# A change to a kernel

A Trainium2 kernel in Tile for eight cores. Each change is traced through the code before it is run; then its result is given, and at the end why.

## The inputs

From the reference program:

~~~python
kernel_name = 'mk_decoder_postln_d1_seqx_r4_9b294b'
~~~

The reference program's inputs, by name, type and shape, before any split over the cores:

~~~text
x: bfloat16 [4, 512, 256]
ctx_1024: bfloat16 [4, 512, 256]
mask_Bx1x1xS2_ff0: bfloat16 [4, 1, 1, 512]
L0_attn_Wq: bfloat16 [256, 256]
L0_attn_bq: bfloat16 [256]
L0_attn_Wk: bfloat16 [256, 256]
L0_attn_bk: bfloat16 [256]
L0_attn_Wv: bfloat16 [256, 256]
L0_attn_bv: bfloat16 [256]
L0_attn_Wg: bfloat16 [256, 1]
L0_attn_bg: bfloat16 [1]
L0_xattn_Wq: bfloat16 [256, 256]
L0_xattn_bq: bfloat16 [256]
L0_xattn_Wk: bfloat16 [256, 256]
L0_xattn_bk: bfloat16 [256]
L0_xattn_Wv: bfloat16 [256, 256]
L0_xattn_bv: bfloat16 [256]
L0_xattn_Wo: bfloat16 [256, 256]
L0_xattn_bo: bfloat16 [256]
L0_ffn_clip_x: bfloat16 [1]
L0_ffn_clip_down: bfloat16 [1]
L0_ffn_w_gate: bfloat16 [704, 256]
L0_ffn_w_up: bfloat16 [704, 256]
L0_ffn_w_down: bfloat16 [256, 704]
~~~

## The kernel

This version passes the check below.

~~~python
from contextlib import ExitStack
import numpy as np
import ml_dtypes
import concourse.bass as bass
import concourse.tile as tile
from concourse import mybir
F32 = mybir.dt.float32
F16 = mybir.dt.float16
BF = mybir.dt.bfloat16
I32 = mybir.dt.int32
ACT = mybir.ActivationFunctionType
OP = mybir.AluOpType
AX = mybir.AxisListType
S = 512
D = 256
H = 16
NQ = 256
FF = 704
FR = 88
MAGIC = 12582912.0
LN510 = float(np.log(510.0))
GROUPS = [list(range(8))]
def input_shard_spec():
    allax = ("core_a", "core_b", "hbm")
    return {
        "x": (("core_a", "core_b"), None, None),
        "ctx_1024": (("core_a", "core_b"), None, None),
        "mask_Bx1x1xS2_ff0": (("core_a", "core_b"), None, None, None),
        "L0_ffn_w_gate": (allax, None),
        "L0_ffn_w_up": (allax, None),
        "L0_ffn_w_down": (allax, None),
    }
def kernel(tc, ins, outs):
    nc = tc.nc
    out_flat = outs[0].flatten_outer_dims() if hasattr(outs[0], "flatten_outer_dims") else outs[0][:, :, :].flatten_outer_dims()
    ident_np = np.zeros((128, 130), np.float32)
    ident_np[:, :128] = np.eye(128)
    par = (np.arange(128) // 16) % 2
    ident_np[:, 128], ident_np[:, 129] = 1 - par, par
    identb_d = nc.inline_tensor(ident_np.astype(ml_dtypes.bfloat16), name="ident_bf")
    dist = np.zeros((2, 128, 4, NQ), np.float32)
    for hf in range(2):
        j = np.arange(128)[:, None, None] + 128 * np.arange(4)[None, :, None]
        i = np.arange(NQ)[None, None, :] + hf * NQ
        dist[hf] = 2.0 - np.abs(i - j)
    dist_d = nc.inline_tensor(dist.reshape(2, 128, 4 * NQ).astype(np.float16), name="dist")
    E = mybir.EngineType
    with (
        tc.sbuf_pool(name="const", bufs=1) as cp,
        tc.sbuf_pool(name="work", bufs=2) as wp,
        tc.sbuf_pool(name="probs", bufs=14) as pp,
        tc.psum_pool(name="ps", bufs=2) as ps,
        ExitStack() as order,
    ):
        order.enter_context(tc.manual_schedule(engines={E.PE, E.Activation, E.DVE}))
        nc.scalar.preload_act_table_set("natural_log_exp_and_others")
        def ct(shape, dt, name):
            return cp.tile(shape, dt, name=name)
        gath_gu = ct([128, 4, 8, FR], BF, "gath_gu")
        gath_d = ct([128, 8, 6, 32], BF, "gath_d")
        mx_all1 = ct([1, 8], F32, "mx_all1")
        mx_all2 = ct([1, 8], F32, "mx_all2")
        fin = ct([128, 2, 8, 256], BF, "fin")
        xa = ct([128, 4, D], BF, "xa")
        nc.sync.dma_start(out=xa[:], in_=ins["x"][0].rearrange("(t p) d -> p t d", p=128))
        identm = ct([128, 130], BF, "identm")
        nc.scalar.dma_start(out=identm[:], in_=identb_d[:, :])
        identb = identm[:, 0:128]
        def load_w(name, eng):
            t = ct([128, 2, D], BF, name + "_raw")
            eng.dma_start(out=t[:], in_=ins[name][:, :].rearrange("(k p) n -> p k n", p=128))
            return t
        wq1 = load_w("L0_attn_Wq", nc.sync)
        bqr = ct([1, D], BF, "bqr")
        nc.scalar.dma_start(out=bqr[:], in_=ins["L0_attn_bq"][:].unsqueeze(0))
        wk1 = load_w("L0_attn_Wk", nc.sync)
        wgr = ct([1, D], BF, "wgr")
        nc.scalar.dma_start(out=wgr[:], in_=ins["L0_attn_Wg"][:, :].rearrange("p n -> n p"))
        bgr = ct([1, 1], BF, "bgr")
        nc.sync.dma_start(out=bgr[:], in_=ins["L0_attn_bg"][:].unsqueeze(0))
        wv1 = load_w("L0_attn_Wv", nc.scalar)
        dsti = ct([128, 4, NQ], F16, "dsti")
        half = nc.sync.partition_id() % 2
        nc.sync.dma_start(out=dsti[:].rearrange("p k q -> p (k q)"), in_=dist_d[bass.ds(half, 1), :, :].rearrange("a p n -> (a p) n"))
        ca = ct([128, 4, D], BF, "ca")
        nc.sync.dma_start(out=ca[:], in_=ins["ctx_1024"][0].rearrange("(t p) d -> p t d", p=128))
        wk2 = load_w("L0_xattn_Wk", nc.sync)
        wv2 = load_w("L0_xattn_Wv", nc.sync)
        wq2 = load_w("L0_xattn_Wq", nc.sync)
        wo2 = load_w("L0_xattn_Wo", nc.sync)
        bv1b = ct([128, D], BF, "bv1b")
        nc.gpsimd.dma_start(out=bv1b[:], in_=ins["L0_attn_bv"][:].unsqueeze(0).broadcast_to([128, D]))
        rows2 = ct([2, D], BF, "rows2")
        nc.gpsimd.dma_start(out=rows2[0:1, :], in_=ins["L0_xattn_bq"][:].unsqueeze(0))
        nc.gpsimd.dma_start(out=rows2[1:2, :], in_=ins["L0_xattn_bv"][:].unsqueeze(0))
        mrow = ct([128, 4], BF, "mrow")
        nc.gpsimd.dma_start(
            out=mrow[:], in_=ins["mask_Bx1x1xS2_ff0"][0, 0, 0, :].rearrange("(k p) -> p k", p=128), allow_slow_non_contiguous=True
        )
        bob = ct([128, D], BF, "bob")
        nc.gpsimd.dma_start(out=bob[:], in_=ins["L0_xattn_bo"][:].unsqueeze(0).broadcast_to([128, D]))
        wg_g = ct([FR, D], BF, "wgate_raw")
        nc.sync.dma_start(out=wg_g[:], in_=ins["L0_ffn_w_gate"][:, :])
        wu_g = ct([FR, D], BF, "wup_raw")
        nc.sync.dma_start(out=wu_g[:], in_=ins["L0_ffn_w_up"][:, :])
        wd_g = ct([32, FF], BF, "wdown_raw")
        nc.sync.dma_start(out=wd_g[:], in_=ins["L0_ffn_w_down"][:, :])
        bcol = ct([128, 2], BF, "bcol")
        nc.gpsimd.dma_start(out=bcol[:, 0:1], in_=ins["L0_ffn_clip_x"][:].unsqueeze(0).broadcast_to([128, 1]))
        nc.gpsimd.dma_start(out=bcol[:, 1:2], in_=ins["L0_ffn_clip_down"][:].unsqueeze(0).broadcast_to([128, 1]))
        warm_b = ct([128, 512], BF, "warm_b")
        nc.vector.memset(warm_b[:].bitcast(I32), 0)
        pe_off = (nc.tensor.partition_id() % 2) * NQ
        def warm(n, tag="m"):
            p = ps.tile([128, 512], F32, name="warm_ps", tag=tag)
            for _ in range(n):
                nc.tensor.matmul(p[:], lhsT=warm_b[:, 0:128], rhs=warm_b[:], start=True, stop=True)
        warm(3)
        pool_off = (nc.gpsimd.partition_id() % 2) * 2
        dve_t = (nc.vector.partition_id() % 2) * 2
        ones_row = ct([1, 128], F32, "ones_row")
        nc.vector.memset(ones_row[:], 1.0)
        ones_rb = ct([1, 128], BF, "ones_rb")
        nc.vector.memset(ones_rb[:], 1.0)
        eps_t = ct([128, 1], F32, "eps_t")
        nc.vector.memset(eps_t[:], 1e-5)
        eps = eps_t[:]
        v1 = ct([128, 4, H, 17], BF, "v1")
        nc.vector.memset(v1[:, :, :, 16], 1.0)
        v2 = ct([128, 4, H, 17], BF, "v2")
        mx2 = ct([128, 4], F32, "mx2")
        nc.vector.memset(mx2[:], 0.0)
        magic_t = ct([128, 1], F32, "magic_t")
        nc.vector.memset(magic_t[:], 1536.0)
        dsend = ct([128, 6, 32], BF, "dsend")
        nc.vector.memset(dsend[:].bitcast(I32), 0)
        identf = ct([128, 130], F32, "identf")
        nc.vector.tensor_copy(out=identf[:], in_=identm[:])
        even, odd = identf[:, 128:129], identf[:, 129:130]
        def psm(name, tag="m"):
            return ps.tile([128, 512], F32, name=name, tag=tag)
        def copy(eng, out, in_):
            if eng is nc.scalar:
                nc.scalar.copy(out=out, in_=in_)
            else:
                eng.tensor_copy(out=out, in_=in_)
        def transpose_half(src, dstT, th, tag, eng, name):
            p = ps.tile([128, 2, 2, 128], BF, name=name + "_ps", tag=tag)
            for t in range(2):
                for k in range(2):
                    nc.tensor.transpose(p[:, k, t, :], src[:, 2 * th + t, k * 128 : (k + 1) * 128], identb)
            copy(eng, dstT[:, :, th * 256 : (th + 1) * 256], p[:].rearrange("p k t n -> p k (t n)"))
        def proj_K(dst, w, srcT, g, eng, tag="m", halves=False):
            if halves:
                for hf in range(2):
                    c = slice(hf * 256, (hf + 1) * 256)
                    p = psm("k_ps", tag)
                    for k in range(2):
                        nc.tensor.matmul(p[:, 0:256], lhsT=w[:, k, g * 128 : (g + 1) * 128], rhs=srcT[:, k, c], start=(k == 0), stop=(k == 1))
                    copy(eng, dst[:, g, c], p[:, 0:256])
                return
            p = psm("k_ps", tag)
            for k in range(2):
                nc.tensor.matmul(p[:], lhsT=w[:, k, g * 128 : (g + 1) * 128], rhs=srcT[:, k, :], start=(k == 0), stop=(k == 1))
            copy(eng, dst[:, g, :], p[:])
        def proj_V(dst, w, srcT, tp, kscale=None, eng=None):
            p = psm("v_ps")
            for t in range(2):
                for k in range(2):
                    nc.tensor.matmul(
                        p[:, t * D : (t + 1) * D], lhsT=srcT[:, k, (2 * tp + t) * 128 : (2 * tp + t + 1) * 128], rhs=w[:, k, :], start=(k == 0), stop=(k == 1)
                    )
            if kscale is None:
                copy(eng, dst[:, 2 * tp : 2 * tp + 2, :, 0:16].rearrange("p t h d -> p (t h) d"), p[:].rearrange("p (a d) -> p a d", d=16))
            else:
                for t in range(2):
                    nc.vector.tensor_scalar(
                        out=dst[:, 2 * tp + t, :, 0:16], in0=p[:, t * D : (t + 1) * D].rearrange("p (h d) -> p h d", d=16),
                        scalar1=kscale[:, 2 * tp + t : 2 * tp + t + 1], scalar2=None, op0=OP.mult,
                    )
        def col_of_row(row, n, name, tag="o"):
            p = ps.tile([128, 2, n], F32, name=name, tag=tag)
            for k in range(2):
                nc.tensor.matmul(p[:, k, :], lhsT=row[:, k * 128 : (k + 1) * 128], rhs=identb[0:n, 0:n], start=True, stop=True)
            return p
        def q_bias(pcols, name):
            t = ct([128, 2, 2], F32, name)
            nc.vector.tensor_scalar(out=t[:, 0, :], in0=pcols, scalar1=even, scalar2=None, op0=OP.mult)
            nc.vector.tensor_scalar(out=t[:, 1, :], in0=pcols, scalar1=odd, scalar2=None, op0=OP.mult)
            return t
        xT = ct([128, 2, S], BF, "xT")
        k1T = ct([128, 2, S], BF, "k1T")
        q1x = ct([128, 2, 2, NQ], BF, "q1x")
        transpose_half(xa, xT, 0, "o", nc.scalar, "xT")
        transpose_half(xa, xT, 1, "o", nc.vector, "xT")
        def q1_mm(g):
            p = psm("q1_ps")
            for k in range(2):
                nc.tensor.matmul(p[:, 0:NQ], lhsT=wq1[:, k, g * 128 : (g + 1) * 128], rhs=xT[:, k, bass.ds(pe_off, NQ)], start=(k == 0), stop=(k == 1))
            return p
        wgc = ct([128, 2], BF, "wgc")
        pbw = ps.tile([128, 2, 2], F32, name="bw_ps", tag="m")
        for n, row in enumerate((bqr, wgr)):
            for k in range(2):
                nc.tensor.matmul(pbw[:, n, k : k + 1], lhsT=row[:, k * 128 : (k + 1) * 128], rhs=identb[0:1, 0:1], start=True, stop=True)
        nc.vector.tensor_copy(out=wgc[:], in_=pbw[:, 1, :])
        qb1 = q_bias(pbw[:, 0, :], "qb1")
        def q1_evac0(t, pq):
            q = slice(t * 128, (t + 1) * 128)
            nc.vector.tensor_scalar(out=q1x[:, 0, 0, q], in0=pq[:, q], scalar1=even, scalar2=qb1[:, 0, 0:1], op0=OP.mult, op1=OP.add)
            nc.vector.tensor_scalar(out=q1x[:, 0, 1, q], in0=pq[:, q], scalar1=odd, scalar2=qb1[:, 1, 0:1], op0=OP.mult, op1=OP.add)
        class Att:
            def __init__(self, kT, qx, v, t, name):
                self.kT, self.qx, self.v, self.t, self.name = kT, qx, v, t, name
                self.O = None
                self.sc, self.P = {}, {}
            def scores(self, i):
                g, pq2, kh = i // 4, (i // 2) % 2, i % 2
                sc = ps.tile([128, 2, 2, 2, 128], F32, name=self.name + "_S", tag="s")
                for kt in range(2):
                    for a in range(2):
                        r = slice(32 * (2 * pq2 + a), 32 * (2 * pq2 + a) + 32)
                        nc.tensor.matmul(
                            sc[:, a, :, kt, :],
                            lhsT=self.kT[r, g, (2 * kh + kt) * 128 : (2 * kh + kt + 1) * 128],
                            rhs=self.qx[r, g, :, self.t * 128 : (self.t + 1) * 128],
                            start=True,
                            stop=True,
                        )
                self.sc[i] = sc
            def exp(self, i):
                P = pp.tile([128, 4, 2, 128], BF, name=self.name + "_P", tag="P")
                nc.scalar.activation(
                    out=P[:].rearrange("p h k q -> p (h k q)"), in_=self.sc.pop(i)[:].rearrange("p a b k q -> p (a b k q)"), func=ACT.Exp, scale=0.25
                )
                self.P[i] = P
            def mul(self, i, eng):
                P, kh = self.P[i], i % 2
                eng.tensor_tensor(
                    out=P[:].rearrange("p h k q -> p h (k q)"),
                    in0=P[:].rearrange("p h k q -> p h (k q)"),
                    in1=pen[:, self.t, 2 * kh : 2 * kh + 2, :].rearrange("p k q -> p (k q)").unsqueeze(1).broadcast_to([128, 4, 256]),
                    op=OP.mult,
                )
            def av(self, pair):
                if self.O is None:
                    self.O = ps.tile([128, H, 17], F32, name=self.name + "_O", tag="o")
                Ps = (self.P.pop(2 * pair), self.P.pop(2 * pair + 1))
                for hh in range(4):
                    h = 4 * pair + hh
                    for kt in range(4):
                        nc.tensor.matmul(self.O[:, h, :], lhsT=Ps[kt // 2][:, hh, kt % 2, :], rhs=self.v[:, kt, h, :], start=(kt == 0), stop=(kt == 3))
        xb = ct([128, 2, D], F32, "xb")
        x1 = ct([128, 2, D], F32, "x1")
        x1b = ct([128, 2, D], BF, "x1b")
        x1r = ct([128, 2, D], F32, "x1r")
        x1T = ct([128, 2, NQ], BF, "x1T")
        q2x = ct([128, 2, 2, NQ], BF, "q2x")
        cbias = ct([128, D], F32, "cbias")
        cT_all = ct([128, 2, S], BF, "cT_all")
        k2T = ct([128, 2, S], BF, "k2T")
        pen = ct([128, 2, 4, 128], BF, "pen")
        x2 = ct([128, 2, D], F32, "x2")
        x2b = ct([128, 2, D], BF, "x2b")
        x2T = ct([128, 2, NQ], BF, "x2T")
        mx1 = ct([128, 2], F32, "mx1")
        A = [Att(k1T, q1x, v1, 0, "s0"), Att(k1T, q1x, v1, 1, "s1"), Att(k2T, q2x, v2, 0, "c0"), Att(k2T, q2x, v2, 1, "c1")]
        def ln_stats(r, mv=None):
            st = wp.tile([128, 6], F32, name="st")
            nc.vector.bn_stats(out=st[:], in_=r)
            mv = mv or wp.tile([128, 2], F32, name="mv")
            nc.vector.bn_aggr(out=mv[:], in_=st[:])
            return mv
        def ln_rstd(mv, y=None):
            y = y or wp.tile([128, 2], F32, name="y")
            nc.scalar.activation(out=y[:, 0:1], in_=mv[:, 1:2], func=ACT.Ln, bias=eps, scale=1.0)
            nc.scalar.activation(out=y[:, 1:2], in_=y[:, 0:1], func=ACT.Exp, scale=-0.5)
            return mv[:, 0:1], y[:, 1:2]
        def ln_apply(eng, o, r, mean, rstd):
            eng.tensor_scalar(out=o, in0=r, scalar1=mean, scalar2=rstd, op0=OP.subtract, op1=OP.mult)
        rcall = ct([128, 4, H], F32, "rcall")
        def normalize(n, out, lo=0, hi=H):
            O, rc = A[n].O, rcall[:, n, :]
            nc.vector.reciprocal(rc[:, lo:hi], O[:, lo:hi, 16])
            nc.vector.tensor_tensor(
                out=out.rearrange("p (h d) -> p h d", d=16)[:, lo:hi, :], in0=O[:, lo:hi, 0:16],
                in1=rc[:, lo:hi].unsqueeze(2).broadcast_to([128, hi - lo, 16]), op=OP.mult,
            )
        class PostSelf:
            def __init__(self, t):
                self.t = t
            def a(self, safe=None):
                self.r = wp.tile([128, D], F32, name="r1")
                if safe is None:
                    normalize(self.t, self.r[:])
                    safe = self.r[:]
                nc.vector.tensor_tensor(out=self.r[:], in0=safe, in1=xb[:, self.t, :], op=OP.add)
                self.mv = ln_stats(self.r[:])
            def b(self):
                self.mr = ln_rstd(self.mv)
            def c(self, eng=nc.gpsimd):
                t = self.t
                ln_apply(nc.vector, x1b[:, t, :], self.r[:], *self.mr)
                ln_apply(eng, x1[:, t, :], self.r[:], *self.mr)
            def resid(self, eng=nc.gpsimd):
                eng.tensor_tensor(out=x1r[:, self.t, :], in0=x1[:, self.t, :], in1=cbias[:], op=OP.add)
            def d(self):
                t = self.t
                p = ps.tile([128, 2, 128], BF, name="x1T_ps", tag="m")
                for k in range(2):
                    nc.tensor.transpose(p[:, k, :], x1b[:, t, k * 128 : (k + 1) * 128], identb)
                nc.vector.tensor_copy(out=x1T[:, :, t * 128 : (t + 1) * 128], in_=p[:])
            def e(self):
                t = self.t
                p = ps.tile([128, 2, 128], F32, name="q2_ps", tag="m")
                for g in range(2):
                    for k in range(2):
                        nc.tensor.matmul(
                            p[:, g, :], lhsT=wq2[:, k, g * 128 : (g + 1) * 128], rhs=x1T[:, k, t * 128 : (t + 1) * 128], start=(k == 0), stop=(k == 1)
                        )
                for b, m in enumerate((even, odd)):
                    nc.vector.scalar_tensor_tensor(
                        out=q2x[:, :, b, t * 128 : (t + 1) * 128], in0=p[:], scalar=m, in1=qb2[:, b, :].unsqueeze(2).broadcast_to([128, 2, 128]),
                        op0=OP.mult, op1=OP.add,
                    )
        class PostCross:
            def __init__(self, t):
                self.t = t
                self.cn = ct([128, D], BF, "cn%d" % t)
                self.cT = ct([128, 2, 128], BF, "cTn%d" % t)
                self.r = ct([128, D], F32, "r2_%d" % t)
                self.mvt = ct([128, 2], F32, "mv2_%d" % t)
                self.y = ct([128, 2], F32, "y2_%d" % t)
            def a(self, lo=0, hi=H):
                normalize(2 + self.t, self.cn[:], lo, hi)
            def b(self, k):
                p = ps.tile([128, 128], BF, name="cT_ps", tag="m")
                nc.tensor.transpose(p[:], self.cn[:, k * 128 : (k + 1) * 128], identb)
                nc.vector.tensor_copy(out=self.cT[:, k, :], in_=p[:])
            def c(self, mid=None):
                p = psm("wo_ps")
                for k in range(2):
                    nc.tensor.matmul(p[:, 0:D], lhsT=self.cT[:, k, :], rhs=wo2[:, k, :], start=(k == 0), stop=(k == 1))
                nc.vector.tensor_tensor(out=self.r[:], in0=p[:, 0:D], in1=x1r[:, self.t, :], op=OP.add)
                if mid:
                    mid()
                self.mv = ln_stats(self.r[:], self.mvt)
            def d(self):
                self.mr = ln_rstd(self.mv, self.y)
            def e(self):
                t = self.t
                ln_apply(nc.vector, x2[:, t, :], self.r[:], *self.mr)
                nc.vector.tensor_reduce(out=mx1[:, t : t + 1], in_=x2[:, t, :], axis=AX.X, op=OP.max, apply_absolute_value=True)
            def e2(self):
                t = self.t
                ln_apply(nc.vector, x2b[:, t, :], self.r[:], *self.mr)
            def f(self):
                t = self.t
                p = ps.tile([128, 2, 128], BF, name="x2T_ps", tag="m")
                for k in range(2):
                    nc.tensor.transpose(p[:, k, :], x2b[:, t, k * 128 : (k + 1) * 128], identb)
                nc.scalar.copy(out=x2T[:, :, t * 128 : (t + 1) * 128], in_=p[:])
        PS, PC = [PostSelf(0), PostSelf(1)], [PostCross(0), PostCross(1)]
        ac = ct([128, 4], F32, "ac")
        uc = ct([128, 4], F32, "uc")
        zc = ct([128, 4], F32, "zc")
        zj1 = ct([128, 4], F32, "zj1")
        wc = ct([128, 2], F32, "wc")
        uo = ct([128, 2], F32, "uo")
        ur = ct([128, NQ], F32, "ur")
        wr = ct([128, NQ], F32, "wr")
        zr = ct([128, NQ], F32, "zr")
        ub = ct([128, NQ], BF, "ub")
        zb = ct([128, NQ], BF, "zb")
        pA = ct([128, 4, NQ], BF, "pA")
        pB = ct([128, 4, NQ], BF, "pB")
        scs = [ct([128, 4, 128], F32, "pen_sc%d" % t) for t in range(2)]
        scb = [ct([128, 4, 128], BF, "pen_scb%d" % t) for t in range(2)]
        bgc = ct([128, 1], F32, "bgc")
        pbg = ps.tile([128, 1], F32, name="bg_ps", tag="o")
        nc.tensor.matmul(pbg[:], lhsT=ones_rb[:], rhs=bgr[:], start=True, stop=True)
        nc.vector.tensor_copy(out=bgc[:], in_=pbg[:])
        def gate_cols():
            p = ps.tile([128, 4], F32, name="ac_ps", tag="o")
            for t in range(4):
                for k in range(2):
                    nc.tensor.matmul(p[:, t : t + 1], lhsT=xT[:, k, t * 128 : (t + 1) * 128], rhs=wgc[:, k : k + 1], start=(k == 0), stop=(k == 1))
            nc.vector.tensor_scalar(out=ac[:], in0=p[:], scalar1=bgc[:], scalar2=60.0, op0=OP.add, op1=OP.min)
        def gate_u():
            nc.scalar.activation(out=ac[:], in_=ac[:], func=ACT.Exp)
            nc.vector.tensor_scalar(out=ac[:], in0=ac[:], scalar1=1.0, scalar2=None, op0=OP.add)
            nc.vector.reciprocal(uo[:], ac[:, bass.ds(dve_t, 2)])
            nc.vector.reciprocal(uc[:], ac[:])
            nc.vector.tensor_scalar(out=zc[:], in0=uc[:], scalar1=-1.0, scalar2=1.0, op0=OP.mult, op1=OP.add)
            nc.vector.tensor_scalar(out=zj1[:], in0=zc[:], scalar1=1.0, scalar2=None, op0=OP.add)
        def gate_w():
            nc.scalar.activation(out=wc[:], in_=uo[:], func=ACT.Exp, scale=LN510)
        def gate_urow():
            p = ps.tile([128, 2, 128], F32, name="u_ps", tag="m")
            for t in range(2):
                nc.tensor.matmul(p[:, t, :], lhsT=uo[:, t : t + 1].broadcast_to([128, 128]), rhs=identf[:, 0:128], start=True, stop=True)
            nc.vector.tensor_copy(out=ur[:], in_=p[:].rearrange("p t q -> p (t q)"))
            nc.vector.tensor_scalar(out=zr[:], in0=ur[:], scalar1=-1.0, scalar2=1.0, op0=OP.mult, op1=OP.add)
        def gate_wrow():
            p = ps.tile([128, 2, 128], F32, name="w_ps", tag="o")
            for t in range(2):
                nc.tensor.matmul(p[:, t, :], lhsT=wc[:, t : t + 1].broadcast_to([128, 128]), rhs=identf[:, 0:128], start=True, stop=True)
            nc.vector.tensor_copy(out=wr[:], in_=p[:].rearrange("p t q -> p (t q)"))
            for t in range(2):
                q = slice(t * 128, (t + 1) * 128)
                nc.gpsimd.tensor_tensor(out=scs[t][:], in0=dsti[:, :, q], in1=wr[:, q].unsqueeze(1).broadcast_to([128, 4, 128]), op=OP.add)
            nc.vector.tensor_copy(out=ub[:], in_=ur[:])
            nc.vector.tensor_copy(out=zb[:], in_=zr[:])
        def pen_relu():
            for kt in range(4):
                nc.vector.tensor_scalar(out=pA[:, kt, :], in0=ur[:], scalar1=zc[:, kt : kt + 1], scalar2=0.0, op0=OP.subtract, op1=OP.max)
                nc.vector.tensor_scalar(out=pB[:, kt, :], in0=zr[:], scalar1=zj1[:, kt : kt + 1], scalar2=-1.0, op0=OP.subtract, op1=OP.max)
        def pen_scope(t):
            nc.vector.tensor_scalar(out=scb[t][:], in0=scs[t][:], scalar1=1.0, scalar2=1e-32, op0=OP.min, op1=OP.max)
        def pen_mul(t, eng):
            q = slice(t * 128, (t + 1) * 128)
            eng.tensor_tensor(out=pA[:, :, q], in0=pA[:, :, q], in1=ub[:, q].unsqueeze(1).broadcast_to([128, 4, 128]), op=OP.mult)
            eng.tensor_tensor(out=pB[:, :, q], in0=pB[:, :, q], in1=zb[:, q].unsqueeze(1).broadcast_to([128, 4, 128]), op=OP.mult)
            eng.tensor_tensor(out=pA[:, :, q], in0=pA[:, :, q], in1=pB[:, :, q], op=OP.subtract)
            eng.tensor_tensor(out=pA[:, :, q], in0=pA[:, :, q], in1=scb[t][:], op=OP.mult)
        def pen_fin(t):
            q = slice(t * 128, (t + 1) * 128)
            nc.vector.tensor_scalar(out=pen[:, t, :, :], in0=pA[:, :, q], scalar1=1e-32, scalar2=None, op0=OP.max)
        def quant_w(raw, npart, ncol, name):
            am = wp.tile([npart, 1], F32, name=name + "_am")
            nc.vector.tensor_reduce(out=am[:], in_=raw[:], axis=AX.X, op=OP.max, apply_absolute_value=True)
            scl = wp.tile([npart, 1], F32, name=name + "_s")
            nc.vector.tensor_scalar(out=scl[:], in0=am[:], scalar1=1.0 / 127.0, scalar2=None, op0=OP.mult)
            inv = wp.tile([npart, 1], F32, name=name + "_i")
            nc.vector.reciprocal(inv[:], scl[:])
            t1 = wp.tile([npart, ncol], F32, name=name + "_t")
            nc.gpsimd.tensor_scalar(out=t1[:], in0=raw[:], scalar1=inv[:], scalar2=MAGIC, op0=OP.mult, op1=OP.add)
            return t1, scl
        def quant_w2(state, npart, ncol, name):
            t1, scl = state
            nc.vector.tensor_scalar(out=t1[:], in0=t1[:], scalar1=MAGIC + 127.0, scalar2=MAGIC - 128.0, op0=OP.min, op1=OP.max)
            q = wp.tile([npart, ncol], BF, name=name + "_q")
            nc.gpsimd.tensor_scalar(out=q[:], in0=t1[:], scalar1=-MAGIC, scalar2=scl[:], op0=OP.add, op1=OP.mult)
            return q
        gsend = ct([128, 4, FR], BF, "gsend")
        Q = {}
        WS = [(wg_g, FR, D, "qg"), (wu_g, FR, D, "qu"), (wd_g, 32, FF, "qd")]
        def w_quant(n):
            Q[n] = quant_w(*WS[n])
        def w_quant2(n):
            Q[n] = quant_w2(Q[n], *WS[n][1:])
        def w_send():
            p = ps.tile([128, 4, FR], BF, name="wT_ps", tag="m")
            for n in range(2):
                for k in range(2):
                    nc.tensor.transpose(p[:, 2 * n + k, :], Q[n][:, k * 128 : (k + 1) * 128], identb[0:FR, 0:FR])
            nc.vector.tensor_copy(out=gsend[:], in_=p[:])
            p = ps.tile([128, 6, 32], BF, name="dT_ps", tag="m")
            for t in range(6):
                w = 128 if t < 5 else 64
                nc.tensor.transpose(p[0:w, t, :], Q[2][:, 128 * t : 128 * t + w], identb[0:32, 0:32])
            nc.vector.tensor_copy(out=dsend[:, 0:5, :], in_=p[:, 0:5, :])
            nc.vector.tensor_copy(out=dsend[0:64, 5, :], in_=p[0:64, 5, :])
            with tc.collective(replica_groups=GROUPS, shared_outs=[gath_gu[:], gath_d[:]], sems=2, stream="w") as cc:
                s0, s1 = cc.sems
                inc = cc.remote_dma_broadcast_einops(gath_gu[:], gsend[:], remote_sem=s0, repeat="R p a c -> S p a R c")
                inc1 = cc.remote_dma_broadcast_einops(gath_d[:], dsend[:], remote_sem=s1, repeat="R p a c -> S p R a c")
                cc.wait_inc(s0, inc, acquire=[gath_gu[:]])
                cc.wait_inc(s1, inc1, acquire=[gath_d[:]])
        cl = ct([128, 2], F32, "cl")
        def clip_factors_a():
            nc.vector.tensor_scalar(out=cl[:], in0=bcol[:], scalar1=-1.0, scalar2=60.0, op0=OP.mult, op1=OP.min)
        def clip_factors_b():
            nc.scalar.activation(out=cl[:], in_=cl[:], func=ACT.Exp)
            nc.vector.tensor_scalar(out=cl[:], in0=cl[:], scalar1=127.0, scalar2=127.0, op0=OP.mult, op1=OP.add)
            nc.vector.reciprocal(cl[:], cl[:])
        emask = ct([128, 4], F32, "emask")
        bv2b = ct([128, 2, 128], BF, "bv2b")
        def cross_bias_a():
            p = col_of_row(rows2, 2, "b2_ps", tag="m")
            qb = q_bias(p[:, :, 0], "qb2")
            nc.vector.tensor_copy(out=bv2b[:], in_=p[:, :, 1:2].broadcast_to([128, 2, 128]))
            return qb
        def cross_bias_b():
            p = psm("cb_ps")
            for k in range(2):
                nc.tensor.matmul(p[:, 0:D], lhsT=bv2b[:, k, :], rhs=wo2[:, k, :], start=(k == 0), stop=(k == 1))
            nc.vector.tensor_tensor(out=cbias[:], in0=p[:, 0:D], in1=bob[:], op=OP.add)
        def q1_evac():
            p = q1_mm(1)
            nc.scalar.activation(out=q1x[:, 1, 0, :], in_=p[:, 0:NQ], func=ACT.Identity, bias=qb1[:, 0, 1:2], scale=even)
            nc.scalar.activation(out=q1x[:, 1, 1, :], in_=p[:, 0:NQ], func=ACT.Identity, bias=qb1[:, 1, 1:2], scale=odd)
        def unit(n):
            A[n // 8].scores(n % 8)
            A[n // 8].exp(n % 8)
        def mul(n, eng=None):
            A[n // 8].mul(n % 8, eng or nc.vector)
        def av(m):
            A[m // 4].av(m % 4)
        cnt = ct([128, 4], F32, "cnt")
        flag_i = ct([1, 1], I32, "flag_i")
        ones_col = ct([128, 1], F32, "ones_col")
        nc.vector.memset(ones_col[:], 1.0)
        rcf = rcall[:].rearrange("p n h -> p (n h)")
        def count(lo, hi, i, init):
            ok = wp.tile([128, 64], BF, name="cnt_ok")
            nc.vector.tensor_scalar(
                out=ok[:, lo:hi], in0=rcf[:, lo:hi], scalar1=1e-30, scalar2=init, op0=OP.is_ge, op1=OP.add, accum_out=cnt[:, i : i + 1]
            )
            nc.vector.tensor_scalar(
                out=ok[:, lo:hi], in0=rcf[:, lo:hi], scalar1=1e25, scalar2=cnt[:, i : i + 1], op0=OP.is_le, op1=OP.add, accum_out=cnt[:, i + 1 : i + 2]
            )
        def flag_mm():
            p = ps.tile([1, 1], F32, name="flag_ps", tag="o")
            nc.tensor.matmul(p[:], lhsT=ones_col[:], rhs=cnt[:, 3:4], start=True, stop=True)
            return p
        def flag_copy(p):
            nc.vector.tensor_copy(out=flag_i[:], in_=p[:])
        on = ct([128, 4, 128], F32, "safe_on")
        def safe_att(kT, qx, v, bias):
            with tc.For_i(0, 4) as i:
                t, g = i // 2, i % 2
                kg = wp.tile([128, S], BF, name="safe_k")
                nc.vector.tensor_copy(out=kg[:].unsqueeze(1), in_=kT[:, bass.ds(g, 1), :])
                qg = wp.tile([128, 2, 128], BF, name="safe_q")
                vg = wp.tile([128, 4, 8, 17], BF, name="safe_v")
                for b in range(2):
                    nc.vector.tensor_copy(out=qg[:, b, :].unsqueeze(1), in_=qx[:, bass.ds(g, 1), b, bass.ds(t * 128, 128)])
                nc.vector.tensor_copy(out=vg[:], in_=v[:, :, bass.ds(g * 8, 8), :])
                O = ps.tile([128, 8, 17], F32, name="safe_O", tag="o")
                for p in range(4):
                    r = slice(32 * p, 32 * p + 32)
                    sc = ps.tile([128, 2, S], F32, name="safe_S", tag="s")
                    for b in range(2):
                        nc.tensor.matmul(
                            sc[:, b, :], lhsT=qg[r, b, :], rhs=kg[r, :], start=True, stop=True
                        )
                    T = wp.tile([128, 2, S], F32, name="safe_T")
                    nc.vector.scalar_tensor_tensor(out=T[:], in0=sc[:], scalar=0.25, in1=bias(t).broadcast_to([128, 2, S]), op0=OP.mult, op1=OP.add)
                    m = wp.tile([128, 2], F32, name="safe_m")
                    nc.vector.tensor_reduce(out=m[:], in_=T[:], axis=AX.X, op=OP.max)
                    nc.vector.tensor_tensor(out=T[:], in0=T[:], in1=m[:].unsqueeze(2).broadcast_to([128, 2, S]), op=OP.subtract)
                    P = wp.tile([128, 2, S], BF, name="safe_P")
                    nc.scalar.activation(out=P[:].rearrange("p b k -> p (b k)"), in_=T[:].rearrange("p b k -> p (b k)"), func=ACT.Exp)
                    pt = ps.tile([128, 2, 4, 128], BF, name="safe_PT", tag="m")
                    for b in range(2):
                        for k in range(4):
                            nc.tensor.transpose(pt[:, b, k, :], P[:, b, k * 128 : (k + 1) * 128], identb)
                    PT = wp.tile([128, 2, 4, 128], BF, name="safe_PTs")
                    nc.scalar.copy(out=PT[:].rearrange("p b k q -> p (b k q)"), in_=pt[:].rearrange("p b k q -> p (b k q)"))
                    for b in range(2):
                        for k in range(4):
                            nc.tensor.matmul(
                                O[:, 2 * p + b, :], lhsT=PT[:, b, k, :], rhs=vg[:, k, 2 * p + b, :], start=(k == 0), stop=(k == 3)
                            )
                rc = wp.tile([128, 8], F32, name="safe_rc")
                nc.vector.reciprocal(rc[:], O[:, :, 16])
                nc.vector.tensor_tensor(
                    out=on[:, bass.ds(i, 1), :].rearrange("p a (h d) -> p (a h) d", d=16), in0=O[:, :, 0:16],
                    in1=rc[:].unsqueeze(2).broadcast_to([128, 8, 16]), op=OP.mult,
                )
        lpen = ct([128, 2, S], F32, "lpen")
        lmask = ct([128, S], F32, "lmask")
        v2s = ct([128, 4, H, 17], BF, "v2s")
        def safe_path():
            for t in range(2):
                p = ps.tile([128, 4, 128], BF, name="lp_ps", tag="m")
                for k in range(4):
                    nc.tensor.transpose(p[:, k, :], pen[:, t, k, :], identb)
                nc.scalar.activation(out=lpen[:, t, :], in_=p[:].rearrange("p k q -> p (k q)"), func=ACT.Ln, scale=float(2.0**53))
            p = psm("lm_ps")
            for k in range(4):
                nc.tensor.matmul(p[:, k * 128 : (k + 1) * 128], lhsT=mrow[:, k : k + 1].broadcast_to([128, 128]), rhs=identb, start=True, stop=True)
            nc.vector.tensor_scalar(out=lmask[:], in0=p[:], scalar1=-1e9, scalar2=None, op0=OP.mult)
            nc.vector.memset(v2s[:, :, :, 16], 1.0)
            proj_V(v2s, wv2, cT_all, 0, eng=nc.scalar)
            proj_V(v2s, wv2, cT_all, 1, eng=nc.scalar)
            safe_att(k1T, q1x, v1, lambda t: lpen[:, bass.ds(t, 1), :])
            for t in range(2):
                PS[t].a(on[:, 2 * t : 2 * t + 2, :].rearrange("p a n -> p (a n)"))
                PS[t].b()
                PS[t].c(nc.vector)
                PS[t].d()
                PS[t].e()
                PS[t].resid(nc.vector)
            safe_att(k2T, q2x, v2s, lambda t: lmask[:].unsqueeze(1))
            for t in range(2):
                nc.vector.tensor_copy(out=PC[t].cn[:], in_=on[:, 2 * t : 2 * t + 2, :].rearrange("p a n -> p (a n)"))
                PC[t].b(0)
                PC[t].b(1)
                PC[t].c()
                PC[t].d()
                if t == 0:
                    PC[0].e()
                    PC[0].e2()
                    PC[0].f()
        def ctxT(th, eng):
            transpose_half(ca, cT_all, th, "m", eng, "cT")
        def S_(n):
            A[n // 8].scores(n % 8)
        def X_(n):
            A[n // 8].exp(n % 8)
        gate_cols()
        pq = q1_mm(0)
        gate_u()
        gate_w()
        q1_evac0(0, pq)
        proj_K(k1T, wk1, xT, 0, nc.scalar, halves=True)
        S_(0)
        S_(1)
        X_(0)
        q1_evac0(1, pq)
        gate_urow()
        gate_wrow()
        S_(2)
        X_(1)
        pen_relu()
        X_(2)
        S_(3)
        X_(3)
        proj_K(k1T, wk1, xT, 1, nc.scalar)
        q1_evac()
        S_(4)
        S_(5)
        nc.gpsimd.tensor_tensor(out=xb[:], in0=xa[:, bass.ds(pool_off, 2), :], in1=bv1b[:].unsqueeze(1).broadcast_to([128, 2, D]), op=OP.add)
        X_(4)
        pen_scope(0)
        pen_mul(0, nc.vector)
        pen_fin(0)
        X_(5)
        S_(6)
        order.close()
        order.enter_context(tc.manual_schedule(engines={E.Activation, E.DVE}))
        proj_V(v1, wv1, xT, 0, eng=nc.scalar)
        S_(7)
        X_(6)
        proj_V(v1, wv1, xT, 1, eng=nc.scalar)
        X_(7)
        mul(0)
        mul(1)
        pen_scope(1)
        pen_mul(1, nc.gpsimd)
        S_(8)
        ctxT(0, nc.scalar)
        mul(2)
        mul(3)
        S_(9)
        X_(8)
        av(0)
        mul(4)
        mul(5)
        ctxT(1, nc.scalar)
        av(1)
        S_(10)
        X_(9)
        mul(6)
        mul(7)
        av(2)
        av(3)
        S_(11)
        X_(10)
        pen_fin(1)
        mul(9, nc.gpsimd)
        PS[0].a()
        X_(11)
        S_(12)
        proj_K(k2T, wk2, cT_all, 0, nc.scalar)
        S_(13)
        X_(12)
        qb2 = cross_bias_a()
        mul(8)
        PS[0].b()
        PS[0].c()
        X_(13)
        S_(14)
        mul(10)
        mul(11, nc.gpsimd)
        PS[0].d()
        X_(14)
        S_(15)
        proj_K(k2T, wk2, cT_all, 1, nc.scalar)
        mul(12)
        mul(13, nc.gpsimd)
        PS[0].e()
        X_(15)
        nc.scalar.activation(out=emask[:], in_=mrow[:], func=ACT.Exp, scale=-1e9)
        mul(14)
        S_(16)
        S_(17)
        mul(15)
        av(4)
        av(5)
        X_(16)
        av(6)
        av(7)
        proj_V(v2, wv2, cT_all, 0, emask)
        S_(18)
        X_(17)
        nc.vector.tensor_copy(out=v2[:, :, :, 16], in_=emask[:].unsqueeze(2).broadcast_to([128, 4, H]))
        PS[1].a()
        S_(19)
        X_(18)
        S_(20)
        proj_V(v2, wv2, cT_all, 1, emask)
        w_quant(0)
        X_(19)
        PS[1].b()
        PS[1].c()
        S_(21)
        X_(20)
        w_quant(1)
        PS[1].d()
        S_(22)
        X_(21)
        PS[1].e()
        S_(23)
        X_(22)
        av(8)
        w_quant2(0)
        w_quant(2)
        w_quant2(1)
        S_(24)
        X_(23)
        av(9)
        cross_bias_b()
        PS[0].resid()
        PS[1].resid()
        S_(25)
        X_(24)
        av(10)
        w_quant2(2)
        clip_factors_a()
        S_(26)
        X_(25)
        clip_factors_b()
        av(11)
        S_(27)
        X_(26)
        PC[0].a()
        S_(28)
        X_(27)
        PC[0].b(0)
        PC[0].b(1)
        av(12)
        PC[0].c()
        count(0, 48, 0, 0.0)
        S_(29)
        X_(28)
        w_send()
        av(13)
        S_(30)
        X_(29)
        PC[0].d()
        PC[0].e()
        PC[0].e2()
        S_(31)
        X_(30)
        order.close()
        order.enter_context(tc.manual_schedule(engines={E.PE, E.Activation, E.DVE}))
        PC[1].a(0, 8)
        X_(31)
        av(14)
        PC[1].b(0)
        PC[1].a(8, 12)
        PC[0].f()
        av(15)
        PC[1].a(12, 16)
        PC[1].b(1)
        count(48, 64, 2, cnt[:, 1:2])
        PC[1].c(lambda: flag_copy(flag_mm()))
        PC[1].d()
        good = nc.values_load(flag_i[:], min_val=0, max_val=16384)
        with tc.If(good < 16384):
            safe_path()
        PC[1].e()
        def global_max(cols, dst, stream, which, mid):
            n = len(cols)
            p = ps.tile([1, n, 128], F32, name="gm_ps", tag="m")
            for i, c in enumerate(cols):
                nc.tensor.transpose(p[:, i, :], c, identf[:, 0:128])
            ms = ct([1, 1], F32, "gm_s" + str(which))
            nc.vector.tensor_reduce(out=ms[:], in_=p[:], axis=AX.XY, op=OP.max)
            msc = ct([1, 1], F32, "gm_c" + str(which))
            nc.vector.tensor_tensor(out=msc[:], in0=ms[:], in1=cl[0:1, which : which + 1], op=OP.mult)
            with tc.collective(replica_groups=GROUPS, shared_outs=[dst[:]], sems=1, stream=stream) as cc:
                (sem,) = cc.sems
                inc = cc.remote_dma_broadcast_einops(dst[:], msc[:], remote_sem=sem, repeat="R p f -> S p (R f)")
                cc.wait_inc(sem, inc, acquire=[dst[:]])
            mid()
            p = ps.tile([128, 8], F32, name="gb_ps", tag="m")
            nc.tensor.matmul(p[:], lhsT=ones_row[:], rhs=dst[:], start=True, stop=True)
            scl = ct([128, 1], F32, "gscl" + str(which))
            nc.vector.tensor_reduce(out=scl[:], in_=p[:], axis=AX.X, op=OP.max)
            inv = ct([128, 1], F32, "ginv" + str(which))
            nc.vector.reciprocal(inv[:], scl[:])
            return scl, inv
        def mid1():
            warm(3, "s")
            PC[1].e2()
            PC[1].f()
            nc.scalar.preload_act_table_set("silu_and_others")
            warm(3, "s")
        sx, ix = global_max([mx1[:, 0:1], mx1[:, 1:2]], mx_all1, "m1", 0, mid1)
        warm(4, "s")
        xt = ct([128, 2, NQ], F16, "xq_t")
        xqT = ct([128, 2, NQ], BF, "xqT")
        nc.scalar.activation(out=xt[:, 1, :], in_=x2T[:, 1, :], func=ACT.Identity, bias=magic_t[:], scale=ix[:])
        nc.vector.tensor_scalar(out=xt[:, 0, :], in0=x2T[:, 0, :], scalar1=ix[:], scalar2=1536.0, op0=OP.mult, op1=OP.add)
        nc.vector.tensor_scalar(out=xt[:], in0=xt[:], scalar1=1663.0, scalar2=1408.0, op0=OP.min, op1=OP.max)
        nc.vector.tensor_scalar(out=xqT[:], in0=xt[:], scalar1=1536.0, scalar2=None, op0=OP.subtract)
        hT = ct([128, 6, NQ], F32, "hT")
        for uu in range(3):
            pg = ps.tile([128, 2, 2, NQ], F32, name="ffn_ps", tag="s")
            for n in range(2):
                for tt in range(2):
                    t = 2 * uu + tt
                    w = 128 if t < 5 else 64
                    for k in range(2):
                        nc.tensor.matmul(
                            pg[0:w, n, tt, :], lhsT=gath_gu[:, 2 * n + k, :, :].rearrange("p r c -> p (r c)")[:, 128 * t : 128 * t + w], rhs=xqT[:, k, :], start=(k == 0), stop=(k == 1)
                        )
            sil = wp.tile([128, 2, NQ], F32, name="sil")
            parts = [(128, slice(0, 2))] if uu < 2 else [(128, slice(0, 1)), (64, slice(1, 2))]
            for np_, sl in parts:
                nc.scalar.activation(out=sil[0:np_, sl, :], in_=pg[0:np_, 0, sl, :], func=ACT.Silu, scale=sx[0:np_, :])
            for i, (np_, sl) in enumerate(parts):
                hs = hT[0:np_, 2 * uu + sl.start : 2 * uu + sl.stop, :]
                nc.vector.scalar_tensor_tensor(
                    out=hs.rearrange("p a q -> p (a q)"), in0=pg[0:np_, 1, sl, :].rearrange("p a q -> p (a q)"), scalar=sx[0:np_, :],
                    in1=sil[0:np_, sl, :].rearrange("p a q -> p (a q)"), op0=OP.mult, op1=OP.mult,
                )
                nc.vector.tensor_reduce(out=mx2[0:np_, uu + i : uu + i + 1], in_=hs, axis=AX.XY, op=OP.max, apply_absolute_value=True)
        warm(8, "s")
        mxm = ct([128, 1], F32, "mxm")
        nc.vector.tensor_reduce(out=mxm[:], in_=mx2[:], axis=AX.X, op=OP.max)
        def mid2():
            nc.scalar.preload_act_table_set("natural_log_exp_and_others")
            warm(7, "s")
        sh, ihv = global_max([mxm[:]], mx_all2, "m2", 1, mid2)
        warm(6, "s")
        hq = ct([128, 6, NQ], BF, "hq")
        ht = ct([128, 6, NQ], F16, "ht")
        def hquant1(eng, lo, hi, np_, t):
            q = slice(t * 128, (t + 1) * 128)
            if eng is nc.scalar:
                eng.activation(out=ht[0:np_, lo:hi, q], in_=hT[0:np_, lo:hi, q], func=ACT.Identity, bias=magic_t[0:np_, :], scale=ihv[0:np_, :])
            else:
                eng.tensor_scalar(out=ht[0:np_, lo:hi, q], in0=hT[0:np_, lo:hi, q], scalar1=ihv[0:np_, :], scalar2=1536.0, op0=OP.mult, op1=OP.add)
        def hquant2(lo, hi, np_, t):
            q = slice(t * 128, (t + 1) * 128)
            nc.vector.tensor_scalar(out=ht[0:np_, lo:hi, q], in0=ht[0:np_, lo:hi, q], scalar1=1663.0, scalar2=1408.0, op0=OP.min, op1=OP.max)
        def hquant3(lo, hi, np_, t):
            q = slice(t * 128, (t + 1) * 128)
            nc.vector.tensor_scalar(out=hq[0:np_, lo:hi, q], in0=ht[0:np_, lo:hi, q], scalar1=1536.0, scalar2=None, op0=OP.subtract)
        yb = ct([128, 2, D], BF, "yb")
        class Down:
            def __init__(self, t):
                self.t = t
            def quant(self):
                t = self.t
                hquant1(nc.scalar, 3, 5, 128, t)
                hquant1(nc.scalar, 5, 6, 64, t)
                hquant1(nc.vector, 0, 3, 128, t)
                hquant2(0, 3, 128, t)
                hquant3(0, 3, 128, t)
                hquant2(3, 5, 128, t)
                hquant2(5, 6, 64, t)
                hquant3(3, 5, 128, t)
                hquant3(5, 6, 64, t)
            def mm(self):
                t = self.t
                p = psm("dn_ps")
                for it in range(6):
                    np_ = 128 if it < 5 else 64
                    nc.tensor.matmul(
                        p[:, 0:D], lhsT=hq[0:np_, it, t * 128 : (t + 1) * 128], rhs=gath_d[0:np_, :, it, :], start=(it == 0), stop=(it == 5)
                    )
                self.p = p
            def ln_a(self):
                self.r = wp.tile([128, D], F32, name="r3")
                nc.vector.scalar_tensor_tensor(out=self.r[:], in0=self.p[:, 0:D], scalar=sh[:], in1=x2[:, self.t, :], op0=OP.mult, op1=OP.add)
                self.mv = ln_stats(self.r[:])
            def ln_b(self):
                self.mr = ln_rstd(self.mv)
            def fin(self):
                t = self.t
                ln_apply(nc.vector, yb[:, t, :], self.r[:], *self.mr)
                with tc.collective(replica_groups=GROUPS, shared_outs=[fin[:, t, :, :]], sems=1, stream="f%d" % t) as cc:
                    (sem,) = cc.sems
                    inc = cc.remote_dma_broadcast_einops(fin[:, t, :, :], yb[:, t, :], remote_sem=sem, repeat="R p f -> S p R f")
                    cc.wait_inc(sem, inc, acquire=[fin[:, t, :, :]])
                eng = nc.sync if t == 0 else nc.scalar
                eng.dma_start(out=out_flat.rearrange("(r t p) d -> t p r d", t=2, p=128)[t], in_=fin[:, t, :, :])
        DN = [Down(0), Down(1)]
        DN[0].quant()
        DN[0].mm()
        DN[1].quant()
        DN[0].ln_a()
        DN[0].ln_b()
        DN[1].mm()
        DN[0].fin()
        DN[1].ln_a()
        DN[1].ln_b()
        DN[1].fin()
~~~

## The check

Each version is built for the chip and then run in the instruction-level simulator with its race detector on. The run must end, and the outputs must be finite and agree with the reference within bounds. A version can fail by a data race, a semaphore race, a deadlock, NaN or inf, wrong values, a read of memory that it has not written, or a refusal by the build. The simulator fills memory that was never written with NaN and refuses most reads of bytes that still belong to an earlier tile. Tile gives a tile its slot at its first write; tiles of one tag take their slots in the order in which the code first writes them, while other ready work may be reordered; a deadlock over slots is found when the kernel is built.

## Change 1, to the kernel above

~~~diff
--- before.py
+++ after.py
@@ -809,27 +809,32 @@
         nc.vector.tensor_scalar(out=xt[:], in0=xt[:], scalar1=1663.0, scalar2=1408.0, op0=OP.min, op1=OP.max)
         nc.vector.tensor_scalar(out=xqT[:], in0=xt[:], scalar1=1536.0, scalar2=None, op0=OP.subtract)
         hT = ct([128, 6, NQ], F32, "hT")
-        for uu in range(3):
-            pg = ps.tile([128, 2, 2, NQ], F32, name="ffn_ps", tag="s")
+        folds = []
+        for i, (t0, nt, np_) in enumerate(((0, 2, 128), (2, 2, 128), (4, 1, 128), (5, 1, 64))):
+            pg = ps.tile([128, 2, nt, NQ], F32, name="ffn_ps%d" % nt, tag="s" if nt == 2 else "m")
             for n in range(2):
-                for tt in range(2):
-                    t = 2 * uu + tt
-                    w = 128 if t < 5 else 64
+                for tt in range(nt):
+                    t = t0 + tt
                     for k in range(2):
                         nc.tensor.matmul(
-                            pg[0:w, n, tt, :], lhsT=gath_gu[:, 2 * n + k, :, :].rearrange("p r c -> p (r c)")[:, 128 * t : 128 * t + w], rhs=xqT[:, k, :], start=(k == 0), stop=(k == 1)
+                            pg[0:np_, n, tt, :], lhsT=gath_gu[:, 2 * n + k, :, :].rearrange("p r c -> p (r c)")[:, 128 * t : 128 * t + np_], rhs=xqT[:, k, :],
+                            start=(k == 0), stop=(k == 1),
                         )
             sil = wp.tile([128, 2, NQ], F32, name="sil")
-            parts = [(128, slice(0, 2))] if uu < 2 else [(128, slice(0, 1)), (64, slice(1, 2))]
-            for np_, sl in parts:
-                nc.scalar.activation(out=sil[0:np_, sl, :], in_=pg[0:np_, 0, sl, :], func=ACT.Silu, scale=sx[0:np_, :])
-            for i, (np_, sl) in enumerate(parts):
-                hs = hT[0:np_, 2 * uu + sl.start : 2 * uu + sl.stop, :]
-                nc.vector.scalar_tensor_tensor(
-                    out=hs.rearrange("p a q -> p (a q)"), in0=pg[0:np_, 1, sl, :].rearrange("p a q -> p (a q)"), scalar=sx[0:np_, :],
-                    in1=sil[0:np_, sl, :].rearrange("p a q -> p (a q)"), op0=OP.mult, op1=OP.mult,
-                )
-                nc.vector.tensor_reduce(out=mx2[0:np_, uu + i : uu + i + 1], in_=hs, axis=AX.XY, op=OP.max, apply_absolute_value=True)
+            nc.scalar.activation(out=sil[0:np_, 0:nt, :], in_=pg[0:np_, 0, :, :], func=ACT.Silu, scale=sx[0:np_, :])
+            hs = hT[0:np_, t0 : t0 + nt, :]
+            nc.vector.scalar_tensor_tensor(
+                out=hs.rearrange("p a q -> p (a q)"), in0=pg[0:np_, 1, :, :].rearrange("p a q -> p (a q)"), scalar=sx[0:np_, :],
+                in1=sil[0:np_, 0:nt, :].rearrange("p a q -> p (a q)"), op0=OP.mult, op1=OP.mult,
+            )
+            if nt == 2:
+                fold = ct([128, NQ], F32, "fold%d" % i)
+                nc.gpsimd.tensor_tensor(out=fold[:], in0=hT[:, t0, :], in1=hT[:, t0 + 1, :], op=OP.abs_max)
+                folds.append((fold[:], 128, i))
+            else:
+                folds.append((hT[0:np_, t0, :], np_, i))
+        for f, np_, i in (folds[0], folds[2], folds[3], folds[1]):
+            nc.vector.tensor_reduce(out=mx2[0:np_, i : i + 1], in_=f, axis=AX.X, op=OP.max, apply_absolute_value=True)
         warm(8, "s")
         mxm = ct([128, 1], F32, "mxm")
         nc.vector.tensor_reduce(out=mxm[:], in_=mx2[:], axis=AX.X, op=OP.max)
@@ -896,9 +901,9 @@
         DN[0].mm()
         DN[1].quant()
         DN[0].ln_a()
+        DN[1].mm()
         DN[0].ln_b()
-        DN[1].mm()
+        DN[1].ln_a()
         DN[0].fin()
-        DN[1].ln_a()
         DN[1].ln_b()
         DN[1].fin()
~~~

### Trace

1. The diff, in order.
 - FFN loop: three trips become four, (t0, nt, np_) = (0,2,128), (2,2,128), (4,1,128), (5,1,64). `pg` becomes `[128, 2, nt, NQ]`, tag "s" for nt = 2 and tag "m" for nt = 1.
 - Matmul: `w` becomes `np_`, and `t = t0 + tt`.
 - Silu and `scalar_tensor_tensor`: one each per trip, on `pg`, `sil[0:np_, 0:nt, :]` and `hT[0:np_, t0 : t0 + nt, :]`.
 - New GpSimd `tensor_tensor` with `OP.abs_max` into new tiles `fold0` and `fold1`.
 - The `mx2` reductions move after the loop, in trip order 0, 2, 3, 1.
 - Tail: `DN[1].mm()` moves before `DN[0].ln_b()`, and `DN[1].ln_a()` before `DN[0].fin()`.

2. PSUM size. With nt = 2 the tile is 2·2·256·4 = 4096 bytes, two banks, as before. With nt = 1 it is 2·1·256·4 = 2048 bytes, one bank. Tag "m" already has one-bank tiles (`psm`, `[128, 512]` F32). Tag "s" takes 2 × 2 banks, "m" 2 × 1; in "o", `O` of 16·17·4 = 1088 bytes pads to one bank, twice. The total stays at 8 banks.

3. Accumulation bits. Does a `start=True` spoil an open group, now that both n share a bank when nt = 1? Trip 2: n=0 at bytes 0–1023 runs k=0 with start, then k=1 with stop. Only then does n=1 at bytes 1024–2047 start. The Trainium skill's PSUM page says the first matmul clears bits over the whole bank and not data, so the finished n=0 sums stay. n=1, k=1 finds its own columns set by k=0 and adds. Trip 0 does the same over tt within each bank. Trip 3 writes 64 partitions, whole quadrants. The inner k loop closes each group before the next opens.

4. Bank conflict. For nt = 1, could the Silu read of `pg[.., 0, ..]` run while PE writes `pg[.., 1, ..]` in the same bank? All four matmuls of the trip precede the Silu in the code, and Tile serializes same-bank accesses of two engines within a tensor, so Silu follows the n=1 writes too. DVE's read of n=1 takes `sil` as an operand, so it follows the Silu's read. No overlap remains.

5. Slots of tag "m". PE, Activation and DVE are in manual order here. First writes run: `gm_ps` (m1), `x2T_ps` in `mid1`, `gb_ps`, trip 2 `pg`, trip 3 `pg`, `gm_ps` (m2), `gb_ps`, `dn_ps`, `dn_ps`.
 - Trip 2 needs the slot of `x2T_ps`, whose reader is the `nc.scalar.copy` of `PC[1].f()`, earlier on Activation than any Silu.
 - Trip 3 needs the slot of `gb_ps`, whose reader is the DVE reduce into `scl`; that precedes `ix`, hence `xqT`.
 - `gm_ps` (m2) needs the last reader of trip 2's `pg`, its `scalar_tensor_tensor`, which precedes `mxm`.
 No holder waits for a later taker.

6. Slots of tag "s". `warm(4, "s")`, trip 0, trip 1, `warm(8, "s")`. Trip 1 takes the slot of that warm tile, which has no reader; trip 0 takes the one of the preceding warm tile. `warm(8)` waits for trip 0's two readers. Those need PE trip 0, which is earlier on PE. This closes.

7. `sil` ring, two slots, four trips. Trip 2's Silu waits for trip 0's DVE multiply; trip 3's for trip 1's. Those multiplies depend only on earlier work. DVE no longer has reductions between multiplies, so nothing in DVE order stands between them that waits on GpSimd. No cycle.

8. Unwritten bytes. Trip 2 writes `sil[0:128, 0:1]` and reads the same; trip 3 writes and reads `sil[0:64, 0:1]`. `pg[0:64]` in trip 3 is written by matmuls with lhsT columns 640–703, the last of 704. `hT` index 5 exists for partitions 0–63 only. Does a fold read it over 128 partitions? Folds run only for t0 = 0 (indices 0, 1) and t0 = 2 (indices 2, 3), each written over 128 partitions. The single-tile entries use `hT[0:np_, t0, :]`, with np_ = 64 for index 5. Closed.

9. The new GpSimd instruction. Both inputs and the output are SBUF F32 `[128, 256]`; no PSUM operand. The GPSIMD page refuses PSUM and allows elementwise arithmetic, merely slower. Does `abs_max` exist for this engine? The Trainium skill does not list ALU operations per engine, so a refusal by the build is not excluded; no line shows one. In value, max(|a|, |b|) is what the deleted two-tile absolute reduction needed. The later reduce still has `apply_absolute_value=True`, harmless on nonnegative data.

10. Ordering of the fold. DVE writes `hT`, GpSimd reads it and writes `fold`, DVE reads `fold`: Tile tracks each RAW dependency across engines. GpSimd is outside the manual schedule, and its fold depends only on the DVE multiplies of its own trip. DVE waits for fold 0 after all four multiplies, and for fold 1 last. Neither fold waits for a reduce, so no cycle. `ct` is given names "fold0" and "fold1", separate const tiles, so the bufs=1 pool does not make the second wait for the first. Growth is 2 KiB per partition, small.

11. `mx2` columns. Tuples carry i = 0, 2, 3, 1. Columns 0, 1, 2 receive 128 partitions and column 3 receives partitions 0–63, as the old `uu + i` gave (0, 1, 2, 3). The rest of column 3 is the 0.0 of `nc.vector.memset(mx2[:], 0.0)`. `mxm` reads all four afterwards in DVE order. Each source is 2-D reduced over X, giving one value per partition.

12. Tail order. PE: `DN[0].mm`, `DN[1].mm`. DVE: quant 0, quant 1, ln_a 0, ln_a 1, fin 0, fin 1. Activation: quant pieces, ln_b 0, ln_b 1. `DN[1].ln_a` waits for `DN[1].mm`, which waits for quant 1, earlier on DVE. `DN[0].fin` waits for ln_b 0, which waits for ln_a 0. No loop.

13. Slots in the tail. `r3` and `mv` of both halves are now alive together, since ln_a 1 precedes the reads of `DN[0].fin`. The pool has `bufs=2`: two `r3`, two `mv`. A third live `mv` would deadlock, but earlier ones end with `PostSelf`, and `PostCross` uses its own `mvt`. `y` of half 1 is still written after `DN[0].fin` in the code, and two slots exist anyway. `dn_ps` has two slots, the second taken from `gb_ps` (m2), read before `ihv`. Exactly two slots suffice.

14. Collectives. `DN[0].fin()` still precedes `DN[1].fin()`, with streams "f0" and "f1", their own semaphores and disjoint `fin[:, t]`. `yb[:, t]` is written just before each send. No wait or increment is removed.

15. Weighing. The riskiest new access is the GpSimd fold over `hT`; it closes on `hT[:, t0 + 1, :]` being written in full by the same trip's `scalar_tensor_tensor`. What stays open is only whether `abs_max` is accepted on GpSimd. No race, cycle or wrong index emerged, so the forecast is that the version passes, with a build refusal as the remaining possibility.

Verdict before the run: it passes the check (chance of passing: 85 in 100).

### Result

The version was refused by the build.

~~~text
AssertionError: tensor_tensor on nc.gpsimd: abs_max with in0 dt.float32, in1 dt.float32 and out dt.float32 has no Pool-engine datapath: with a floating-point out the Pool engine runs only pow, or add, subtract and mult on floating-point inputs (neuron-cc: NCC_IBIR766 "the Pool engine only supports pow/add/subtract/mult for float TensorTensor", or NCC_IXCG966 / NCC_IXCG083 when in0 is a 32- or 64-bit integer); use nc.vector.tensor_tensor
~~~

## Trying a fix

The message refuses a `tensor_tensor` on `nc.gpsimd` whose op is `abs_max` and whose in0, in1 and out are float32. With a floating-point output the Pool engine runs only `pow`, or `add`, `subtract` and `mult` on floating-point inputs. The only matching line is the one that writes `fold` from `hT[:, t0, :]` and `hT[:, t0 + 1, :]`, both F32; change 1 added it. Step 9 left this refusal open without settling it. A repair has to form the larger absolute value of the two tiles on an engine that has the operation, which the message names as `nc.vector`. The four Pool operations give no maximum, and plain `OP.max` would lose large negative values. The other printed Pool `tensor_tensor` calls use only `OP.add`, `OP.mult` and `OP.subtract`, so they need no repair.

~~~diff
--- before.py
+++ after.py
@@ -830,5 +830,5 @@
             if nt == 2:
                 fold = ct([128, NQ], F32, "fold%d" % i)
-                nc.gpsimd.tensor_tensor(out=fold[:], in0=hT[:, t0, :], in1=hT[:, t0 + 1, :], op=OP.abs_max)
+                nc.vector.tensor_tensor(out=fold[:], in0=hT[:, t0, :], in1=hT[:, t0 + 1, :], op=OP.abs_max)
                 folds.append((fold[:], 128, i))
             else:
~~~

The fold moves to the engine that the message names, with the same operands, so the Pool rule no longer applies. In the manual DVE order it follows its trip's multiply and waits for nothing later, so it adds no cycle. Both inputs start at partition 0. What remains is whether the simulator's `abs_max` equals max(|a|, |b|), and whether an earlier build refusal hid a fault in the slots of tag "m" or in the tail. Steps 5, 6 and 13 count those slots and find room, so passing is likely. Chance of passing: 86 in 100.

The patched version stopped with an error in the simulator.

~~~text
concourse.bass_interp.WorkerFailure: Worker process crashed during simulation: 1 (exit code 1), 2 (exit code 1), 3 (exit code 1), 4 (exit code 1), 5 (exit code 1), 6 (exit code 1), 7 (exit code 1), 8 (exit code 1)
Worker 1 raised NotImplementedError: DVE TensorTensor wait:S[DVE_88]>=212 out=[dt.float32@fold0_1544_set:[[256, 128], [1, 256]]] in=[dt.float32@hT_1531_set:[[1536, 128], [1, 256]], dt.float32@hT_1531_set+256:[[1536, 128], [1, 256]]] op=AluOpType.abs_max  update:S[DVE_88]++1 layer=timed_kernel: abs_max has no VectorE implementation on trn2 (neuron-cc rejects it); use GpSimd
(The other workers' errors are in this exception's `raised`, and on stderr.)
~~~

### A second try, on top of the first

The first try cured the build refusal, but its patch fell short: the kernel now builds, and the moved instruction meets a second limit. The message shows the DVE TensorTensor into `fold0`, reading `hT` at offsets 0 and 256, and says that `abs_max` has no VectorE implementation on trn2. Its advice to use GpSimd meets the first refusal again, since a float Pool TensorTensor has only `pow`, `add`, `subtract` and `mult`. No elementwise `abs_max` of two tensors therefore serves on either engine. A repair needs the largest absolute value of both tiles from an accepted instruction. The base kernel has one: `tensor_reduce` with `OP.max` and `apply_absolute_value=True` over `AX.XY` of `hs`. Only the fold goes; the four trips, their tags, the reductions after the loop and the tail order stay.

~~~diff
--- before.py
+++ after.py
@@ -828,12 +828,7 @@
                 in1=sil[0:np_, 0:nt, :].rearrange("p a q -> p (a q)"), op0=OP.mult, op1=OP.mult,
             )
-            if nt == 2:
-                fold = ct([128, NQ], F32, "fold%d" % i)
-                nc.vector.tensor_tensor(out=fold[:], in0=hT[:, t0, :], in1=hT[:, t0 + 1, :], op=OP.abs_max)
-                folds.append((fold[:], 128, i))
-            else:
-                folds.append((hT[0:np_, t0, :], np_, i))
+            folds.append((hs, np_, i))
         for f, np_, i in (folds[0], folds[2], folds[3], folds[1]):
-            nc.vector.tensor_reduce(out=mx2[0:np_, i : i + 1], in_=f, axis=AX.X, op=OP.max, apply_absolute_value=True)
+            nc.vector.tensor_reduce(out=mx2[0:np_, i : i + 1], in_=f, axis=AX.XY, op=OP.max, apply_absolute_value=True)
         warm(8, "s")
         mxm = ct([128, 1], F32, "mxm")
~~~

Each `hs` is `[np_, nt, NQ]`, the same shapes that the base kernel reduced over `AX.XY` in its passing version. Columns 0 to 3 of `mx2` get the same values, and index 5 is read on 64 partitions only. No `abs_max` remains. The later reductions only keep `hT` readable longer, and `hT` has its own tile. The remaining risk lies after the point of the crash, in the tail with two live `r3` and `mv`, where two slots suffice. Chance of passing: 93 in 100.

The patched version passed the check.

The run confirms the patched kernel: four trips, tags, later reductions and tail order pass together, none tested alone; it was not run on a chip. The patch cures the fault for the check and gives up the Pool fold, so that work returns to DVE.

## Why change 1 failed

The op, the engine and the dtypes decide the case; no ordering or slot matters. The Pool list comes from the first message: a float `tensor_tensor` on `nc.gpsimd` takes only four operations. The second fault has its own rule, from the second message: on trn2 VectorE has no elementwise `abs_max` of two tensors either. Before the change, `nc.vector.tensor_reduce` with `OP.max` and `apply_absolute_value=True` took the absolute maximum of each part of `hT`, so neither rule was met.

On a chip. The build refuses this version, so no program exists and nothing reaches a chip.

The trace in hindsight. Step 9 reached the deciding line and asked the right question, "Does `abs_max` exist for this engine?", but left it open. Step 15 repeated it as open and still forecast a pass, which the verdict put at 85 in 100. That the GPSIMD page allows elementwise arithmetic did not show that every ALU operation is accepted there.

The printed code held a hint, not a proof. Every Pool `tensor_tensor` in the passing kernel uses `add`, `mult` or `subtract`, so `abs_max` was the first op of its kind there. The first try then trusted the first message's pointer to `nc.vector.tensor_tensor`, and the second message refused that as well. No elementwise `abs_max` stood on any engine in the passing kernel, which was the same hint again.

Steps 5, 12 and 13 hold: trip 2's `scalar_tensor_tensor` writes index 4 of `hT`, whose reduction fills column 2 of `mx2`, which `mxm` reads. The patched version keeps the tail order and passed with it.

To carry over. When a change puts a `tensor_tensor` with a floating-point output on `nc.gpsimd`, check its `op=` against the short list in the message (`pow`, or `add`, `subtract` and `mult` on floating-point inputs) and expect the build to refuse any other. Before moving it to `nc.vector`, check the op there too, since an error's advice may lead to a second refusal; prefer an instruction that the passing kernel already uses.
